# A change to a kernel

A Trainium2 kernel in raw Bass. Each change is traced through the code before it is run; then its result is given, and at the end why.

## The inputs

From the reference program:

~~~python
kernel_name = 'mk_xattn_ffn_d2_seqx_r8_2e4a65'
~~~

The reference program's inputs, by name, type and shape:

~~~text
x: float32 [16, 128, 128]
ctx_768: float32 [16, 128, 96]
L0_xattn_wq: float32 [128, 128]
L0_xattn_bq: float32 [128]
L0_xattn_wk: float32 [96, 128]
L0_xattn_bk: float32 [128]
L0_xattn_wv: float32 [96, 128]
L0_xattn_bv: float32 [128]
L0_xattn_wo: float32 [128, 128]
L0_xattn_bo: float32 [128]
L0_ffn_gate_w: float32 [8, 128]
L0_ffn_We: float32 [8, 128, 128]
L1_xattn_Wq: float32 [128, 1024]
L1_xattn_Wk: float32 [96, 1024]
L1_xattn_Wv: float32 [96, 1024]
L1_xattn_Wo: float32 [1024, 128]
L1_xattn_bo: float32 [128]
L1_xattn_q_down: float32 [128, 32]
L1_xattn_q_up: float32 [32, 1024]
L1_xattn_q_alpha: float32 [1]
L1_xattn_k_down: float32 [96, 32]
L1_xattn_k_up: float32 [32, 1024]
L1_xattn_k_alpha: float32 [1]
L1_xattn_v_down: float32 [96, 32]
L1_xattn_v_up: float32 [32, 1024]
L1_xattn_v_alpha: float32 [1]
L1_xattn_o_down: float32 [1024, 32]
L1_xattn_o_up: float32 [32, 128]
L1_xattn_o_alpha: float32 [1]
L1_xattn_Wk_ipa: float32 [96, 1024]
L1_xattn_Wv_ipa: float32 [96, 1024]
L1_ffn_router_w1: float32 [128, 128]
L1_ffn_router_w2: float32 [128, 16]
L1_ffn_w1: float32 [16, 128, 256]
L1_ffn_w2: float32 [16, 128, 256]
L1_ffn_w3: float32 [16, 256, 128]
~~~

## The kernel

This version passes the check below. Parts that the changes do not touch are left out, as marked.

~~~python
from contextlib import ExitStack
import concourse.bass as bass
from concourse import mybir
F32 = mybir.dt.float32
BF16 = mybir.dt.bfloat16
I32 = mybir.dt.int32
ALU = mybir.AluOpType
ACT = mybir.ActivationFunctionType
X = mybir.AxisListType.X
B, S, D = 16, 128, 128
C = 96
H = 16
D0 = D // H
D1 = 64
ID = H * D1
# ... lines 16 to 23 left out
CH = 4
NCH = H // CH
BANK = 512
def named(make, prefix, names):
    return type(prefix, (), {name: make(f"{prefix}_{name}") for name in names.split()})
def after(eng, sem, value):
    if not isinstance(value, int) or value >= 1:
        eng.wait_ge(sem, value)
def there(b):
    return not isinstance(b, int) or 0 <= b < B
# ... lines 34 to 49 left out
def build_program(nc, T, out):
    with ExitStack() as ctx:
        def sb(name, shape, dt=F32):
            return ctx.enter_context(nc.sbuf_tensor(name, shape, dt))
        def sem(name):
            return ctx.enter_context(nc.semaphore(name))
        bank = [ctx.enter_context(nc.psum_tensor(f"bank{n}", [128, BANK], F32)) for n in range(8)]
        MAXB = bank[0]
        SCB = bank[1:3]
        OB = bank[3:5]
        PB = bank[5:7]
        TB = bank[7]
        def blocks(b_, rows=128):
            return b_[0:rows, :].rearrange("p (g n) -> p g n", g=CH)
        ident = sb("ident", [128, 128])
        ident_bf = sb("ident_bf", [128, 128], BF16)
        pick = sb("pick", [H, H, 128], BF16)
# ... lines 67 to 74 left out
        class Arena:
# ... lines 76 to 78 left out
            def again(self):
                self.at = 0
            def take(self, shape, dt=F32):
                rows, dims = shape[0], shape[1:]
                n = 1
                for d in dims:
                    n *= d
                words = n if dt in (F32, I32) else n // 2
                assert self.at + words <= self.size, (self.at + words, self.size)
                flat = self.tile[0:rows, self.at:self.at + words]
                self.at += words
                if dt != F32:
                    flat = flat.bitcast(dt)
                letters = "abcde"[:len(dims)]
                return flat.rearrange(f"p ({' '.join(letters)}) -> p {' '.join(letters)}",
                                      **dict(zip(letters, dims)))
        early = Arena("early", 15872)
        late = Arena("late", 11776)
        wide = Arena("wide", 8192)
        ctx_in = sb("ctx_in", [128, 2, C])
        xn = sb("xn", [128, 2, D])
        xT = sb("xT", [128, 2, 128])
        cT = sb("cT", [C, 2, 128])
        qT = sb("qT", [128, 2, 128])
        q_bf = sb("q_bf", [128, 2, 128], BF16)
        kT = wide.take([128, 2, H, S])
        x_bf = sb("x_bf", [128, 2, 128], BF16)
# ... lines 106 to 115 stand in the diff
        negmaxT = sb("negmaxT", [128, 2, 128], BF16)
        pT = sb("pT", [128, 2, CH, 128])
        rsum = sb("rsum", [128, 2, H])
        o = wide.take([128, 2, ID])
        oT = wide.take([128, 2, 8, 128])
        attn1_slots = late.at
        wq0 = early.take([D, D])
        wk0 = early.take([C, D])
        bq0 = sb("bq0", [128, 1])
# ... lines 125 to 131 stand in the diff
        we = early.take([D, E0, D])
        lower = sb("lower", [128, E0, E0])
        ys = early.take([128, 2, E0, D])
        ysum = sb("ysum", [128, 2, D])
        attn0_end, early.at = early.at, 0
        xn0 = early.take([128, B, D])
        xT0 = early.take([128, B, 128])
        lg = early.take([128, B, E0])
        beat = early.take([128, B, E0, E0])
        tie = early.take([128, B, E0, E0])
        nbeat = early.take([128, B, E0])
        top0 = early.take([128, B])
        ew = early.take([128, B, E0])
        wsum = early.take([128, B])
# ... lines 146 to 152 stand in the diff
        mT = late.take([C, H, D])
        wv1 = late.take([C, ID])
        wo1 = late.take([128, 8, D])
        bo1 = sb("bo1", [1, D])
        alpha = sb("alpha", [128, 4])
        ipa_k = late.take([D, B, H * IPA])
        ipa_v = sb("ipa_v", [H * IPA, B, D])
        ipa_s = sb("ipa_s", [128, 2, H, IPA])
        ipa_max = sb("ipa_max", [128, 2, H])
        ipa_sum = sb("ipa_sum", [128, 2, H])
        ipa_pT = sb("ipa_pT", [H * IPA, 2, 128])
        late_end, late.at = late.at, 0
        down = late.take([128, 3, RANK])
        down_o = late.take([128, 8, RANK])
        up = late.take([RANK, 3, ID])
        up_o = late.take([RANK, D])
        ctx_ipa = late.take([B * IPA, C])
        assert late.at <= attn1_slots
        late.at = late_end
        wki, wvi = o[0:C, 0, :], o[0:C, 1, :]
        wq1T, ipa_v_rows = oT[:, 0, :, :], oT[:, 1, :, :]
        wk1T = kT[:, 1, 0:8, 0:C]
        ipa_kT, ipa_vT = (kT[:, 0, 8 * n:8 * n + 8, :].rearrange("p c (b t j) -> p c b t j", b=B, t=2) for n in (0, 1))
        early.again()
        rw1 = early.take([D, D])
        rw2 = early.take([D, E1])
        rw2_wide = early.take([D, 8 * (D + E1)])
        ew1 = early.take([D, 4, F1])
        ew2 = early.take([D, 4, F1])
        ew3 = early.take([128, 4, F1 // 128, D])
        count_i = early.take([128, 128], I32)
        count = early.take([128, 128])
        eo_all = early.take([128, B, EG, D])
        xn_all = early.take([128, B, D])
        late.again()
        xgT = late.take([D, B, E1, CAP])
        hs = late.take([128, 2, 2, 512])
        late_mark = late.at
        oh_bf = late.take([128, 2, EG, 128], BF16)
        late.at = late_mark
        sg = late.take([128, 2, 512])
        xT4, hT4 = pT, oT
        oh = kT
        wide.again()
        ohw = wide.take([128, B, EG, 128])
        probs = sb("probs", [128, 2, 128])
        ex_max = sb("ex_max", [128, 2, 1])
        ex_sum = sb("ex_sum", [128, 2, 1])
        top = sb("top", [128, 2, CAP])
        top_at = sb("top_at", [128, 2, CAP], mybir.dt.uint32)
        top_at_f = sb("top_at_f", [128, 2, CAP])
        slot_at = sb("slot_at", [128, B, EG])
# ... lines 205 to 211 stand in the diff
        A = named(sem, "a", "ctx_in xn tr xc_T qk qm km v q_sb k_sb v_sb q_bf k_bf smax maxed negT negT_sb "
                            "score exp pv rsum o oTr oT_sb proj x_new stats")
        F = named(sem, "f", "gate_tr gateT lower xn tr xT logit step ex slot y ys0 ys1 ysum x_new stats")
        W = named(sem, "w", "turned downT alpha zeros made taken out back")
        Z = named(sem, "z", "ctx_in xn tr xc_T x_bf k0 k1 k2 k3 v0 v1 k0_sb k1_sb k2_sb k3_sb v0_sb v1_sb k_bf "
                            "smax maxed negT negT_sb score exp pv rsum o oTr0 oTr1 oT_sb proj x_new stats "
                            "ipa_score ipa_step ipa_sub ipa_exp ipa_p ipa_turn ipa_pT")
        R = named(sem, "r", "wide count xn tr xT hid h logit step ex turned slot")
        G = named(sem, "g", "xn row turned oh got xg")
        X1 = named(sem, "x", "w0 w1 w2 w3 gv silu h eo eo_act eo_dve")
        w_in = (X1.w0, X1.w1, X1.w2, X1.w3)
        Y = named(sem, "y", "sum x_new stored")
        FOLDS = 19
        def fold_bank(s):
            return OB[s] if s < 2 else bank[(6, 7, 0, 5)[(s - 2) % 4]]
        def engines_meet(eng, n):
            eng.drain().then_inc(phase_end, 1)
            eng.wait_ge(phase_end, 5 * n)
        def act_exp(act, Z, keys, width, b, j):
            act.wait_ge(Z.score, b * NCH + j + 1)
            after(act, Z.pv, b * NCH + j - 1)
            act.activation(pT[0:keys, j % 2, :, :], blocks(SCB[j % 2], keys), ACT.Exp,
                           scale=float(width) ** -0.5).then_inc(Z.exp, 1)
        def dve_max(dve, Z, f, j, column, keys):
            dve.wait_ge(Z.smax, f * NCH + j + 1)
            after(dve, Z.negT, f)
            dve.tensor_reduce(negmax[:, column:column + CH], blocks(MAXB)[:, :, 0:keys], X, ALU.max,
                              negate=True).then_inc(Z.maxed, 1)
        def dve_negmaxT(dve, Z, f, uf, width):
            dve.wait_ge(Z.negT, f + 1)
            dve.tensor_copy(negmaxT[0:width, uf, :], TB[0:width, 0:128]).then_inc(Z.negT_sb, 1)
        def dve_xn(dve, Z, b, u):
            dve.tensor_scalar(xn[:, u, :], x_all[:, b, :], mv[:, b, 0:1], rstd[:, b, :],
                              ALU.subtract, ALU.mult).then_inc(Z.xn, 1)
        def dve_residual(dve, Z, t, add):
            dve.tensor_tensor(x_all[:, t, :], add, x_all[:, t, :], ALU.add).then_inc(Z.x_new, 1)
# ... lines 248 to 250 left out
        def pe_transpose_in(pe, Z, to, f, uf, freed):
            pe.wait_ge(Z.xn, f + 1)
            pe.wait_ge(Z.ctx_in, f + 1)
            after(pe, Z.v_sb, freed)
            pe.transpose(to[:, 0:128], xn[:, uf, :], ident[:, :])
            pe.transpose(to[0:C, 128:256], ctx_in[:, uf, :], ident[:, :]).then_inc(Z.tr, 1)
# ... lines 257 to 260 left out
        def pool_ctx(pool, Z, b, u):
            after(pool, Z.tr, b - 1)
            pool.tensor_copy(ctx_in[:, u, :], ctx_all[:, b, :]).then_inc(Z.ctx_in, 1)
        def experts(eng, first, body):
            first(0, 0, 0)
            with eng.Fori(0, EG - 1) as i:
                for q in range(4):
                    body(i * 4 + q, i, q)
            for q in range(4):
                body(E1 - 4 + q, EG - 1, q)
        def rw2_of(b):
            return rw2_wide[:, 128 * (b % 8):128 * (b % 8) + 128]
        def eo_got(q, half, n):
            return bank[4 + 2 * (q % 2) + half][32 * n:32 * n + 32, 0:2 * D].rearrange("p (k d) -> p k d", k=2)
        def eo_rows(g, q, half, n):
            return eo_all[32 * q:32 * q + 32, :, :, :].rearrange("p (h k n) g d -> p h n g k d", h=2, k=2)[:, half, n, g, :, :]
        @block.sync
        def _(sp):
            def load(first, end, x_done, ctx_done):
                sp.dma_start(x_all[:, first:end, :], T["x"][first:end, :, :].rearrange("b s d -> s b d")).then_inc(x_done, 16)
                sp.dma_start(ctx_all[:, first:end, :], T["ctx_768"][first:end, :, :].rearrange("b s c -> s b c"))\
                    .then_inc(ctx_done, 16)
            load(0, 2, got.x0, got.ctx0)
            sp.dma_start(wq0[:, :], T["L0_xattn_wq"]).then_inc(got.attn0, 16)
            sp.dma_start(wk0[:, :], T["L0_xattn_wk"]).then_inc(got.attn0, 16)
            for bias, name in ((bq0, "L0_xattn_bq"), (bk0, "L0_xattn_bk")):
# ... lines 287 to 293 stand in the diff
            sp.dma_start(we[:, :, :], T["L0_ffn_We"].rearrange("e d m -> d e m")).then_inc(got.ffn0, 16)
            for w, name in ((wq1, "Wq"), (wk1, "Wk"), (wv1, "Wv")):
                sp.dma_start(w[:, :], T["L1_xattn_" + name]).then_inc(got.attn1, 16)
            sp.dma_start(wo1[:, :, :], T["L1_xattn_Wo"].rearrange("(c p) n -> p c n", p=128)).then_inc(got.attn1, 16)
            sp.dma_start(bo1[:, :], T["L1_xattn_bo"].rearrange("(a n) -> a n", a=1)).then_inc(got.attn1, 16)
            for n, name in enumerate("qkvo"):
                sp.dma_start(alpha[:, n:n + 1], T[f"L1_xattn_{name}_alpha"].rearrange("(a n) -> a n", a=1)
                             .broadcast_to((128, 1))).then_inc(got.attn1, 16)
            for n, (name, rows) in enumerate((("q", D), ("k", C), ("v", C))):
                sp.dma_start(down[0:rows, n, :], T[f"L1_xattn_{name}_down"]).then_inc(got.attn1, 16)
                sp.dma_start(up[:, n, :], T[f"L1_xattn_{name}_up"]).then_inc(got.attn1, 16)
            sp.dma_start(down_o[:, :, :], T["L1_xattn_o_down"].rearrange("(c p) r -> p c r", p=128)).then_inc(got.attn1, 16)
            sp.dma_start(up_o[:, :], T["L1_xattn_o_up"]).then_inc(got.attn1, 16)
            sp.dma_start(ctx_ipa[:, :], T["ctx_768"][:, ORG:S, :].rearrange("b j c -> b j c")).then_inc(got.attn1, 16)
            sp.dma_start(wki[:, :], T["L1_xattn_Wk_ipa"]).then_inc(got.attn1, 16)
            sp.dma_start(wvi[:, :], T["L1_xattn_Wv_ipa"]).then_inc(got.attn1, 16)
            engines_meet(sp, 1)
            sp.wait_ge(W.taken, FOLDS)
            sp.dma_start(ipa_v_dram.rearrange("b r c n -> (b r) c n"), ipa_v_rows[:, :, :]).then_inc(W.out, 16)
            sp.wait_ge(W.out, 16)
            for c in range(8):
                sp.dma_start(ipa_v[8 * c:8 * c + 8, :, :], ipa_v_dram[:, :, c, :].rearrange("b r n -> r b n"))\
                    .then_inc(W.back, 16)
            engines_meet(sp, 2)
            sp.dma_start(rw1[:, :], T["L1_ffn_router_w1"]).then_inc(got.route, 16)
            sp.dma_start(rw2[:, :], T["L1_ffn_router_w2"]).then_inc(got.route, 16)
            def expert_weights(e, q):
                for slot, w in ((ew1, "L1_ffn_w1"), (ew2, "L1_ffn_w2")):
                    sp.dma_start(slot[:, q, :], T[w][e, :, :]).then_inc(w_in[q], 16)
                sp.dma_start(ew3[:, q, :, :], T["L1_ffn_w3"].rearrange("e (c p) n -> e p c n", p=128)[e, :, :, :])\
# ... lines 324 to 338 left out
        def _(pool):
            pool.memset(minus_half[:, :], -0.5).then_inc(made.consts, 1)
            pool.memset(ident[:, :], 0.0).then_inc(made.ident, 1)
            pool.memset(ident_bf[:, :], 0.0).then_inc(made.ident, 1)
            pool.wait_ge(made.ident, 2)
            for m in (ident, ident_bf):
                pool.affine_select(out=m[:, :], in_=m[:, :], compare_op=ALU.not_equal, fill=1.0, base=0,
                                   pattern=[[-1, 128]], channel_multiplier=1).then_inc(made.ident, 1)
            pool.memset(ones_row[:, :], 1.0).then_inc(made.ident, 1)
            pool.memset(hmask[:, :], 1.0).then_inc(made.hmask, 1)
            for base, way in ((0, 1), (D0 - 1, -1)):
                pool.wait_ge(made.hmask, 1 if way == 1 else 2)
                pool.affine_select(out=hmask[:, :], in_=hmask[:, :], compare_op=ALU.is_ge, fill=0.0, base=base,
                                   pattern=[[-D0 * way, H]], channel_multiplier=way).then_inc(made.hmask, 1)
            pool.memset(negmax[:, :], 0.0).then_inc(made.consts, 1)
# ... lines 354 to 361 left out
            pool.memset(pick[:, :, :], 0.0).then_inc(made.pick, 1)
            pool.wait_ge(made.pick, 1)
            pool.affine_select(out=pick[:, :, :], in_=pick[:, :, :], compare_op=ALU.not_equal, fill=1.0,
                               base=0, pattern=[[-1, H], [0, 128]], channel_multiplier=1).then_inc(made.pick, 1)
# ... lines 366 to 380 left out
            pool.wait_ge(W.made, 19)
# ... lines 382 to 393 left out
            pool.memset(rw2_wide[:, :], 0.0).then_inc(R.wide, 1)
            pool.iota(count_i[:, :], [[1, 128]], base=0, channel_multiplier=0).then_inc(R.count, 1)
            pool.wait_ge(R.count, 1)
            pool.tensor_copy(count[:, :], count_i[:, :]).then_inc(R.count, 1)
            pool.wait_ge(got.route, 32)
            pool.wait_ge(R.wide, 1)
            pool.tensor_copy(rw2_wide[:, :].rearrange("p (b n) -> p b n", b=8)[:, :, 0:E1],
                             rw2[:, :].unsqueeze(1).broadcast_to((D, 8, E1))).then_inc(R.wide, 1)
            rstds(4, 0, B - 2)
            rstds(4, B - 2, B)
            engines_meet(pool, 3)
            def body(b, u):
                pool.wait_ge(R.tr, 4)
                after(pool, G.got, b - 1)
                pool.tensor_copy(xn[:, u, :], xn_all[:, b, :]).then_inc(G.xn, 1)
            body(0, 0)
            body(1, 1)
            with pool.Fori(0, B // 2 - 1) as i:
                body(i * 2 + 2, 0)
                body(i * 2 + 3, 1)
            engines_meet(pool, 4)
# ... lines 415 to 423 stand in the diff
                    dve.bn_aggr(mv[:, b, :], stats[:, b, :]).then_inc(ln.mv, 1)
                dve.wait_ge(ln.mv, (n - 1) * B + end)
                dve.tensor_scalar(veps[:, first:end], mv[:, first:end, 1], EPS, None, ALU.add).then_inc(ln.veps, 1)
            def first_statistics(first, end, loaded):
                dve.wait_ge(loaded, 16)
                for b in range(first, end):
                    dve_stats(dve, ln, b)
                variances(ln.stats, 1, first, end)
            first_statistics(0, 2, got.x0)
            dve.wait_ge(ln.rstd, 1)
            dve_xn(dve, A, 0, 0)
            dve.wait_ge(got.attn0, 16 * 8)
            dve.wait_ge(made.consts, 2)
# ... lines 437 to 447 stand in the diff
                    first_statistics(2, B, got.x)
                if there(t):
                    norm(t, uo)
                if there(f):
                    dve.wait_ge(A.q_sb, f + 1)
                    dve.tensor_tensor(qm[:, uo, :, :], qT[:, uo, :].unsqueeze(1).broadcast_to((128, H, 128)),
# ... lines 454 to 463 stand in the diff
                if there(f):
                    dve_max(dve, A, f, 0, 0, S)
                if there(t):
                    dve_stats(dve, A, t)
                if there(f):
                    for j in range(1, NCH):
                        dve_max(dve, A, f, j, CH * j, S)
                    dve_negmaxT(dve, A, f, uo, H)
                if isinstance(b, int) and b == 0:
                    dve.wait_ge(ln.rstd, 2)
                if there(b + 2):
                    dve_xn(dve, A, b + 2, u)
            pipelined(dve, body, lambda: variances(A.stats, 2, 0, B - 2))
            variances(A.stats, 2, B - 2, B)
            engines_meet(dve, 1)
            dve.wait_ge(F.gate_tr, 1)
            dve.tensor_copy(gateT[:, :], TB[:, 0:E0]).then_inc(F.gateT, 1)
            dve.wait_ge(F.lower, 2)
            for b in range(B):
                if b in (0, B - 2):
                    dve.wait_ge(ln.rstd, 3 if b == 0 else 4)
                dve.tensor_scalar(xn0[:, b, :], x_all[:, b, :], mv[:, b, 0:1], rstd[:, b, :],
                                  ALU.subtract, ALU.mult).then_inc(F.xn, 1)
# ... lines 487 to 494 left out
            step(dve.tensor_copy(lg[:, :, :], PB[0][:, 0:B * E0].rearrange("p (b e) -> p b e", b=B)))
            step(dve.tensor_reduce(top0[:, :], lg[:, :, :], X, ALU.max))
            step(dve.tensor_tensor(ew[:, :, :], lg[:, :, :], top0[:, :].unsqueeze(2).broadcast_to(each), ALU.subtract))
            mine = lg[:, :, :].unsqueeze(3).broadcast_to(pairs)
            other = lg[:, :, :].unsqueeze(2).broadcast_to(pairs)
            step(dve.tensor_tensor(tie[:, :, :, :], other, mine, ALU.is_ge))
            step(dve.tensor_tensor(tie[:, :, :, :], tie[:, :, :, :], lower[:, :, :].unsqueeze(1).broadcast_to(pairs),
                                   ALU.mult))
            step(dve.tensor_tensor(beat[:, :, :, :], other, mine, ALU.is_gt))
            step(dve.tensor_tensor(beat[:, :, :, :], beat[:, :, :, :], tie[:, :, :, :], ALU.max))
            step(dve.tensor_reduce(nbeat[:, :, :], beat[:, :, :, :], X, ALU.add))
            dve.wait_ge(F.ex, 1)
            step(dve.scalar_tensor_tensor(ew[:, :, :], nbeat[:, :, :], 1.5, ew[:, :, :], ALU.is_lt, ALU.mult))
            step(dve.tensor_reduce(wsum[:, :], ew[:, :, :], X, ALU.add))
            step(dve.reciprocal(wsum[:, :], wsum[:, :]))
            step(dve.tensor_tensor(ffn_w[:, :, :], ew[:, :, :], wsum[:, :].unsqueeze(2).broadcast_to(each), ALU.mult))
            def body(b, u):
                t, half = b - 1, E0 // 2
                if there(b):
                    dve.wait_ge(F.y, b + 1)
                    dve.tensor_tensor(ys[:, u, half:E0, :], blocks((SCB, OB)[u][1]),
                                      ffn_w[:, b, half:E0].unsqueeze(2).broadcast_to((128, half, D)), ALU.mult)\
# ... lines 517 to 520 left out
                if there(b):
                    dve.wait_ge(F.ys1, b + 1)
                    dve.wait_ge(F.ys0, 4 * b + 4)
                    dve.tensor_reduce(ysum[:, u, :], ys[:, u, :, :].rearrange("p e d -> p d e"), X, ALU.add)\
# ... lines 525 to 540 left out
            def norm(b, u, j):
                dve.wait_ge(Z.pv, b * NCH + j + 1)
                got_o = OB[j % 2][:, 0:CH * (D1 + 1)].rearrange("p (h d) -> p h d", h=CH)
                sums = rsum[:, u, CH * j:CH * j + CH]
                dve.reciprocal(sums, got_o[:, :, D1]).then_inc(Z.rsum, 1)
                dve.wait_ge(Z.rsum, b * NCH + j + 1)
                dve.tensor_tensor(o[:, u, CH * D1 * j:CH * D1 * (j + 1)].rearrange("p (h d) -> p h d", h=CH),
                                  got_o[:, :, 0:D1], sums.unsqueeze(2).broadcast_to((128, CH, D1)), ALU.mult)\
                    .then_inc(Z.o, 1)
            def ipa_scores(f, uf):
                dve.wait_ge(Z.ipa_score, f + 1)
                sc = TB[:, 0:H * IPA].rearrange("p (h j) -> p h j", h=H)
                dve.tensor_reduce(ipa_max[:, uf, :], sc, X, ALU.max).then_inc(Z.ipa_step, 1)
                dve.wait_ge(Z.ipa_step, f * 3 + 1)
                dve.tensor_tensor(ipa_s[:, uf, :, :], sc, ipa_max[:, uf, :].unsqueeze(2).broadcast_to((128, H, IPA)),
                                  ALU.subtract).then_inc(Z.ipa_sub, 1)
            def ipa_norm(f, uf):
                dve.wait_ge(Z.ipa_exp, f + 1)
                dve.tensor_reduce(ipa_sum[:, uf, :], ipa_s[:, uf, :, :], X, ALU.add).then_inc(Z.ipa_step, 1)
                dve.wait_ge(Z.ipa_step, f * 3 + 2)
                dve.reciprocal(ipa_sum[:, uf, :], ipa_sum[:, uf, :]).then_inc(Z.ipa_step, 1)
                dve.wait_ge(Z.ipa_step, f * 3 + 3)
                dve.tensor_tensor(ipa_s[:, uf, :, :], ipa_s[:, uf, :, :],
                                  ipa_sum[:, uf, :].unsqueeze(2).broadcast_to((128, H, IPA)), ALU.mult)\
                    .then_inc(Z.ipa_p, 1)
            def body(b, u):
# ... lines 567 to 569 left out
                if there(f):
                    ipa_scores(f, uo)
                    dve.wait_ge(Z.k0, f + 1)
                    dve.tensor_copy(kT[:, uo, 0:4, 0:ORG], blocks(PB[0])[:, :, 0:ORG]).then_inc(Z.k0_sb, 1)
                if there(b):
                    norm(b, u, 0)
                if there(f):
                    dve.wait_ge(Z.k2, f + 1)
                    dve.tensor_copy(kT[:, uo, 8:12, 0:ORG], blocks(PB[0])[:, :, 0:ORG]).then_inc(Z.k2_sb, 1)
                    ipa_norm(f, uo)
                if there(t):
                    dve.wait_ge(Z.proj, t + 1)
                    dve_residual(dve, Z, t, TB[:, 0:D])
# ... lines 583 to 586 left out
                if there(f):
                    dve.wait_ge(Z.v0, f + 1)
                    dve.tensor_copy(v1[0:ORG, uo, 0:8, 0:D1], PB[0][0:ORG, :].rearrange("p (h d) -> p h d", h=8))\
# ... lines 590 to 592 left out
                if there(f):
                    dve_max(dve, Z, f, 1, CH, ORG)
                    dve_max(dve, Z, f, 2, 2 * CH, ORG)
                    dve.wait_ge(Z.ipa_turn, f + 1)
                    dve.tensor_copy(ipa_pT[:, uo, :], TB[0:H * IPA, 0:128]).then_inc(Z.ipa_pT, 1)
                    dve_max(dve, Z, f, 3, 3 * CH, ORG)
                if there(b):
                    norm(b, u, 2)
                if there(f):
                    dve_negmaxT(dve, Z, f, uo, H)
# ... lines 603 to 607 left out
            for b in range(B):
                if b in (0, B - 2):
                    dve.wait_ge(ln.rstd, 7 if b == 0 else 8)
                dve.tensor_scalar(xn_all[:, b, :], x_all[:, b, :], mv[:, b, 0:1], rstd[:, b, :],
                                  ALU.subtract, ALU.mult).then_inc(R.xn, 1)
            steps = 0
            def ready():
                nonlocal steps
                after(dve, R.step, steps - 1)
# ... lines 617 to 621 left out
            for t in range(2):
                dve.wait_ge(R.ex, t + 1)
                ready()
                dve.tensor_reduce(ex_sum[:, t, :], probs[:, t, :], X, ALU.add).then_inc(R.step, 1)
            for t in range(2):
                ready()
                dve.reciprocal(ex_sum[:, t, :], ex_sum[:, t, :]).then_inc(R.step, 1)
            for t in range(2):
                ready()
                dve.tensor_scalar(probs[:, t, :], probs[:, t, :], ex_sum[:, t, :], None, ALU.mult).then_inc(R.step, 1)
# ... lines 632 to 646 left out
            for t in range(2):
                ready()
                dve.tensor_reduce(ex_sum[:, t, :], top[:, t, :], X, ALU.add).then_inc(R.step, 1)
            for t in range(2):
                ready()
                dve.tensor_scalar(ex_sum[:, t, :], ex_sum[:, t, :], 1e-9, None, ALU.add).then_inc(R.step, 1)
            for t in range(2):
                ready()
                dve.reciprocal(ex_sum[:, t, :], ex_sum[:, t, :]).then_inc(R.step, 1)
            for t in range(2):
                ready()
                dve.tensor_scalar(top[:, t, :], top[:, t, :], ex_sum[:, t, :], None, ALU.mult).then_inc(R.step, 1)
# ... lines 659 to 666 left out
            def body(b, u):
                after(dve, G.turned, b - 1)
# ... lines 669 to 677 left out
            def gated(e, g, q):
                for c in range(2):
                    dve.wait_ge(X1.silu, 2 * e + c + 1)
                    dve.tensor_tensor(hs[:, q % 2, c, :], sg[:, c, :], bank[2 * c + 1][:, :], ALU.mult)\
                        .then_inc(X1.h, 1)
            def body(e, g, q):
                if there_expert(e + 1):
                    gated(e + 1, g, q + 1)
                for k in range(EG):
                    dve.tensor_scalar(ohw[:, e, k, :], count[:, :], slot_at[:, e, k:k + 1],
                                      slot_w[:, e, k:k + 1], ALU.is_equal, ALU.mult)
# ... lines 689 to 695 left out
            with dve.Fori(0, B // 2) as i:
                for u in range(2):
                    b = i * 2 + u
                    dve.wait_ge(Y.sum, b + 1)
                    dve.tensor_tensor(x_all[:, b, :], bank[u][:, 0:D], x_all[:, b, :], ALU.add).then_inc(Y.x_new, 1)
        @block.scalar
        def _(act):
            act.preload_act_table(ACT.Exp)
            act.wait_ge(got.attn0, 16 * 8)
            act.wait_ge(made.hmask, 3)
            def body(b, u):
                f, uf = b + 1, 1 - u
                if there(f):
                    act_transposed_in(act, A, PB[1], f, uf)
                if there(b):
                    act_exp(act, A, S, D0, b, 0)
                if there(f):
                    act.wait_ge(A.qk, f + 1)
                    act.activation(qT[:, uf, :], PB[0][:, 0:128], ACT.Identity, bias=bq0[:, :])\
                        .then_inc(A.q_sb, 1)
                    act.activation(q_bf[:, uf, :], PB[0][:, 0:128], ACT.Identity, bias=bq0[:, :])\
                        .then_inc(A.q_bf, 1)
                    act.activation(kT[:, uf, 0, :], PB[0][:, 128:256], ACT.Identity, bias=bk0[:, :])\
                        .then_inc(A.k_sb, 1)
                    act.wait_ge(A.k_sb, f + 1)
                    for h in range(H):
                        if h == 8 and there(b):
                            act_exp(act, A, S, D0, b, 1)
                        ins = act.activation(km_bf[:, uf, h, :], kT[:, uf, 0, :], ACT.Copy, scale=hmask[:, h:h + 1])
                        if h % CH == CH - 1:
                            ins.then_inc(A.km, 1)
                elif there(b):
                    act_exp(act, A, S, D0, b, 1)
                if there(b):
                    act_exp(act, A, S, D0, b, 2)
                    act_exp(act, A, S, D0, b, 3)
# ... lines 732 to 737 left out
            for n, rows in enumerate((D, C, C)):
                act.activation(downT[:, n, 0:rows], blocks(PB[0], RANK)[:, n, 0:rows], ACT.Copy,
# ... lines 740 to 743 left out
            def take(s):
                act.wait_ge(W.made, s + 1)
                got_w = fold_bank(s)
                if s < 2:
                    to, got_w = wq1T[:, 4 * s:4 * s + 4, :], blocks(got_w)
                elif s < 4:
                    to = wk1T[:, 4 * (s - 2):4 * (s - 2) + 4, :]
                    got_w = got_w[:, 0:4 * C].rearrange("p (c k) -> p c k", c=4)
                elif s < 6:
                    to, got_w = wv1[:, 512 * (s - 4):512 * (s - 4) + 512], got_w[0:C, :]
                elif s < 8:
                    to, got_w = wo1[:, 4 * (s - 6):4 * (s - 6) + 4, :], blocks(got_w)
                elif s < 12:
                    n = s - 8
                    to = mT[:, :, :].rearrange("c (n g t) d -> c n t g d", n=2, t=2)[:, n // 2, n % 2, :, :]
                    got_w = blocks(got_w, C)
                elif s == 12:
                    to, got_w = ctx_ipaT[:, :], got_w[0:C, 0:B * IPA]
                elif s < 15:
                    if s == 13:
                        act.wait_ge(W.zeros, 2)
                    to, got_w = (ipa_kT, ipa_vT)[s - 13], got_w[:, :].rearrange("p (c b j) -> p c b j", c=8, b=B)
                    act.activation(to[0:64, :, :, 0, :], got_w[0:64, :, :, :], ACT.Copy)
                    to, got_w = to[64:128, :, :, 1, :], got_w[64:128, :, :, :]
                elif s < 17:
                    n = s - 15
                    to = ipa_k[:, :, 32 * n:32 * n + 32].rearrange("p b (c r) -> p c b r", c=4)
                    got_w = got_w[:, :].rearrange("p (c b r) -> p c b r", c=4, b=B)
                else:
                    to, got_w = ipa_v_rows[:, 4 * (s - 17):4 * (s - 17) + 4, :], blocks(got_w)
                act.activation(to, got_w, ACT.Copy).then_inc(W.taken, 1)
            take(0)
            take(1)
            for n in range(4):
                act.wait_ge(F.tr, n + 1)
                act.activation(xT0[:, 4 * n:4 * n + 4, :], blocks((TB, MAXB)[n % 2]), ACT.Copy).then_inc(F.xT, 1)
# ... lines 780 to 785 left out
            for b in range(B):
                act.wait_ge(F.y, b + 1)
                after(act, F.ysum, b - 1)
                for e in range(E0 // 2):
                    act.activation(ys[:, b % 2, e, :], blocks((SCB, OB)[b % 2][0])[:, e, :], ACT.Copy,
# ... lines 791 to 794 left out
            def body(b, u):
                f, t, uo = b + 1, b - 1, 1 - u
                if there(f):
                    act_transposed_in(act, Z, TB, f, uo)
# ... lines 799 to 802 left out
                if there(t):
                    for half, done in enumerate((Z.oTr0, Z.oTr1)):
                        act.wait_ge(done, t + 1)
                        act.activation(oT[:, uo, 4 * half:4 * half + 4, :], blocks(PB[half]), ACT.Copy)\
                            .then_inc(Z.oT_sb, 1)
                if there(b):
                    act_exp(act, Z, ORG, D1, b, 1)
                if there(f):
# ... lines 811 to 813 left out
                    for n, (done, copied, other) in enumerate(((Z.k1, Z.k1_sb, Z.k0_sb), (Z.k3, Z.k3_sb, Z.k2_sb))):
                        act.wait_ge(done, f + 1)
                        act.activation(kT[:, uo, 8 * n + 4:8 * n + 8, 0:ORG], blocks(PB[1])[:, :, 0:ORG], ACT.Copy)\
# ... lines 817 to 819 left out
                        after(act, Z.smax, (f - 1) * NCH)
# ... lines 821 to 824 left out
                if there(f):
                    act.wait_ge(Z.v1, f + 1)
                    act.activation(v1[0:ORG, uo, 8:16, 0:D1], PB[1][0:ORG, :].rearrange("p (h d) -> p h d", h=8),
# ... lines 828 to 841 left out
            def body(b, u):
                t = b - 1
                if there(b):
                    act.wait_ge(G.turned, b + 1)
                    after(act, G.got, b - 1)
# ... lines 847 to 859 left out
            def silus(e, g, q):
                for c in range(2):
                    act.wait_ge(X1.gv, 2 * e + c + 1)
                    after(act, X1.h, 2 * e + c - 1)
# ... lines 864 to 875 left out
        def _(pe):
            pe.wait_ge(made.ident, 5)
            pe.wait_ge(got.attn0, 16 * 8)
            def maxima(f, uf, j):
                pe.wait_ge(A.km, f * NCH + j + 1)
                after(pe, A.maxed, f * NCH + j)
                pe.matmul(blocks(MAXB), q_bf[:, uf, :], km_bf[:, uf, CH * j:CH * j + CH, :],
                          start=True, stop=True).then_inc(A.smax, 1)
            def scores(b, u, j):
                if isinstance(b, int) and b == 0:
                    pe.wait_ge(made.pick, 2)
                if j == 0:
                    pe.wait_ge(A.negT_sb, b + 1)
                    pe.wait_ge(A.qm, b + 1)
                    pe.wait_ge(A.k_sb, b + 1)
                after(pe, A.exp, b * NCH + j - 1)
                for g in range(CH):
                    h = CH * j + g
                    to = blocks(SCB[j % 2])[:, g, :]
                    pe.matmul(to, pick[0:H, h, :], negmaxT[0:H, u, :], start=True, stop=False)
                    mm = pe.matmul(to, kT[:, u, 0, :], qm[:, u, h, :], start=False, stop=True)
                mm.then_inc(A.score, 1)
# ... lines 898 to 913 stand in the diff
                if there(f):
# ... lines 915 to 920 stand in the diff
                    pe.matmul(PB[0][:, 0:128], wq0[:, :], xT[:, uo, :], start=True, stop=True)
                    pe.matmul(PB[0][:, 128:256], wk0[:, :], cT[:, uo, :], start=True, stop=True).then_inc(A.qk, 1)
                    pe.matmul(PB[1][:, 0:D], cT[:, uo, :], wv0[:, :], start=True, stop=True).then_inc(A.v, 1)
# ... lines 924 to 934 stand in the diff
                if there(f):
                    maxima(f, uo, 0)
                if there(b):
                    scores(b, u, 2)
                if there(f):
                    maxima(f, uo, 1)
                if there(b):
                    values(b, u, 1)
                if there(f):
                    maxima(f, uo, 2)
                if there(b):
                    scores(b, u, 3)
                if there(f):
                    maxima(f, uo, 3)
                if there(b):
                    values(b, u, 2)
                if there(f):
                    after(pe, A.x_new, f - 1)
                    pe.wait_ge(A.maxed, f * NCH + NCH)
                    pe.matmul(TB[0:H, 0:128], negmax[:, 0:H], ident_bf[:, :], start=True, stop=True)\
                        .then_inc(A.negT, 1)
# ... lines 956 to 960 left out
            pe.transpose(TB[:, 0:E0], gate_in[:, :], ident[0:E0, 0:E0]).then_inc(F.gate_tr, 1)
            pe.wait_ge(got.attn1, 16 * 20)
            for n, rows in enumerate((D, C, C)):
                mm = pe.transpose(PB[0][0:RANK, 128 * n:128 * n + rows], down[0:rows, n, :], ident[0:rows, 0:rows])
            mm.then_inc(W.turned, 1)
            for n in range(2):
                for c in range(4):
                    mm = pe.transpose(blocks(SCB[n], RANK)[:, c, :], down_o[:, 4 * n + c, :], ident[:, :])
                mm.then_inc(W.turned, 1)
            def turned_weights(n, w, part, rows, to):
                for c in range(4):
                    block_c = slice(128 * (4 * n + c), 128 * (4 * n + c) + 128)
                    pe.matmul(to[:, rows * c:rows * c + rows], w[:, block_c], ident[0:rows, 0:rows], start=True, stop=False)
# ... lines 974 to 976 left out
            def fold(s):
# ... lines 978 to 984 left out
                elif s < 6:
                    part = slice(512 * (s - 4), 512 * (s - 4) + 512)
                    pe.matmul(to[0:C, :], ident[0:C, 0:C], wv1[:, part], start=True, stop=False)
                    mm = pe.matmul(to[0:C, :], downT[:, 2, 0:C], up[:, 2, part], start=False, stop=True)
                elif s < 8:
                    for c in range(4):
                        n = 4 * (s - 6) + c
                        pe.matmul(blocks(to)[:, c, :], ident[:, :], wo1[:, n, :], start=True, stop=False)
                        mm = pe.matmul(blocks(to)[:, c, :], downT[:, 3 + n, :], up_o[:, :], start=False, stop=True)
                elif s < 12:
                    n = s - 8
                    rows = slice(D1 * (n % 2), D1 * (n % 2) + D1)
                    for g in range(CH):
                        c = CH * (n // 2) + g
                        mm = pe.matmul(blocks(to, C)[:, g, :], wk1T[rows, c, :], wq1T[rows, c, :], start=True, stop=True)
                elif s == 12:
                    mm = pe.transpose(to[0:C, 0:B * IPA], ctx_ipa[:, :], ident[0:B * IPA, 0:B * IPA])
# ... lines 1002 to 1016 left out
                mm.then_inc(W.made, 1)
# ... lines 1018 to 1021 left out
            def logits(n):
                pe.wait_ge(F.xT, n + 1)
                for b in range(4 * n, 4 * n + 4):
                    mm = pe.matmul(PB[0][:, E0 * b:E0 * b + E0], xT0[:, b, :], gateT[:, :], start=True, stop=True)
                mm.then_inc(F.logit, 1)
            for n in range(4):
                pe.wait_ge(F.xn, 4 * n + 4)
                after(pe, F.xT, n - 1)
                for k in range(4):
                    mm = pe.transpose(blocks((TB, MAXB)[n % 2])[:, k, :], xn0[:, 4 * n + k, :], ident[:, :])
# ... lines 1032 to 1040 left out
            for b in range(B):
# ... lines 1042 to 1044 left out
                for half in range(2):
                    mm = pe.matmul(blocks((SCB, OB)[b % 2][half]), xT0[:, b, :], we[:, 4 * half:4 * half + 4, :],
# ... lines 1047 to 1051 left out
            def maxima(f, uf, j):
# ... lines 1053 to 1055 left out
                after(pe, Z.maxed, f * NCH + j)
                pe.matmul(blocks(MAXB)[:, :, 0:ORG], x_bf[:, uf, :], k_bf[:, uf, CH * j:CH * j + CH, 0:ORG],
                          start=True, stop=True).then_inc(Z.smax, 1)
            def scores(b, u, j):
# ... lines 1060 to 1062 left out
                after(pe, Z.exp, b * NCH + j - 1)
                for g in range(CH):
                    h = CH * j + g
                    to = blocks(SCB[j % 2], ORG)[:, g, :]
                    pe.matmul(to, pick[0:H, h, 0:ORG], negmaxT[0:H, u, :], start=True, stop=False)
                    mm = pe.matmul(to, kT[:, u, h, 0:ORG], xT[:, u, :], start=False, stop=True)
                mm.then_inc(Z.score, 1)
            def values(b, u, j):
# ... lines 1071 to 1074 left out
                after(pe, Z.o, b * NCH + j - 1)
                for g in range(CH):
                    mm = pe.matmul(OB[j % 2][:, (D1 + 1) * g:(D1 + 1) * (g + 1)], pT[0:ORG, j % 2, g, :],
                                   v1[0:ORG, u, CH * j + g, :], start=True, stop=True)
                mm.then_inc(Z.pv, 1)
            def keys(n, uf, f, done, freed_by):
                after(pe, *freed_by)
                for g in range(CH):
                    mm = pe.matmul(blocks(PB[n % 2])[:, g, 0:ORG], mT[:, CH * n + g, :], cT[:, uf, 0:ORG],
                                   start=True, stop=True)
                mm.then_inc(done, 1)
            def body(b, u):
                f, t, uo = b + 1, b - 1, 1 - u
                if there(f):
                    pe.wait_ge(Z.xn, f + 1)
                    pe.wait_ge(Z.ctx_in, f + 1)
                    after(pe, Z.negT_sb, f)
                    pe.transpose(TB[:, 0:128], xn[:, uo, :], ident[:, :])
                    pe.transpose(TB[0:C, 128:256], ctx_in[:, uo, :], ident[:, :]).then_inc(Z.tr, 1)
                if there(b):
                    scores(b, u, 0)
                if there(t):
# ... lines 1097 to 1099 left out
                    for half, done in enumerate((Z.oTr0, Z.oTr1)):
                        for c in range(4):
                            n = 4 * half + c
                            mm = pe.transpose(blocks(PB[half])[:, c, :], o[:, uo, 128 * n:128 * n + 128], ident[:, :])
# ... lines 1104 to 1106 left out
                if there(f):
                    pe.wait_ge(Z.xc_T, 2 * f + 2)
                    pe.matmul(TB[:, 0:H * IPA], xT[:, uo, :], ipa_k[:, f, :], start=True, stop=True)\
                        .then_inc(Z.ipa_score, 1)
                    if there(t):
                        pe.wait_ge(Z.oT_sb, 2 * t + 2)
# ... lines 1113 to 1119 left out
                if there(t):
                    pe.wait_ge(Z.oT_sb, 2 * t + 2)
                    if there(f):
                        pe.wait_ge(Z.ipa_sub, f + 1)
                    for c in range(8):
                        pe.matmul(TB[:, 0:D], oT[:, uo, c, :], wo1[:, c, :], start=(c == 0), stop=False)
                    if isinstance(t, int) and t == 0:
                        pe.wait_ge(W.back, 16 * 8)
                    pe.matmul(TB[:, 0:D], ipa_pT[:, uo, :], ipa_v[:, t, :], start=False, stop=False)
                    pe.matmul(TB[:, 0:D], ones_row[:, :], bo1[:, :], start=False, stop=True).then_inc(Z.proj, 1)
                if there(b):
                    scores(b, u, 2)
                if there(f):
                    maxima(f, uo, 0)
                    for n, (done, freed) in enumerate(((Z.v0, Z.k2_sb), (Z.v1, Z.k3_sb))):
                        pe.wait_ge(freed, f + 1)
                        pe.matmul(PB[n][0:ORG, :], cT[:, uo, 0:ORG], wv1[:, 512 * n:512 * n + 512],
# ... lines 1137 to 1143 left out
                if there(f):
                    maxima(f, uo, 2)
                    after(pe, Z.x_new, f - 1)
                    pe.wait_ge(Z.ipa_p, f + 1)
                    pe.matmul(TB[0:H * IPA, 0:128], ipa_s[:, uo, :, :].rearrange("p h j -> p (h j)"), ident[:, :],
# ... lines 1149 to 1152 left out
                if there(f):
                    pe.wait_ge(Z.maxed, f * NCH + NCH)
                    pe.wait_ge(Z.ipa_pT, f + 1)
                    pe.matmul(TB[0:H, 0:128], negmax[:, 0:H], ident_bf[:, :], start=True, stop=True).then_inc(Z.negT, 1)
# ... lines 1157 to 1161 left out
            def turn(n):
                pe.wait_ge(R.xn, 4 * n + 4)
                after(pe, R.xT, n - 1)
                for k in range(4):
                    mm = pe.transpose(blocks(bank[n % 2])[:, k, :], xn_all[:, 4 * n + k, :], ident[:, :])
                mm.then_inc(R.tr, 1)
            turn(0)
            for n in range(4):
# ... lines 1170 to 1172 left out
                after(pe, R.h, n - 1)
# ... lines 1174 to 1181 left out
            ident4 = ident[:, :].rearrange("p (b g q) -> p q b g", b=8, g=EG)
# ... lines 1183 to 1189 left out
            def body(b, u):
                t = b - 1
                if there(b):
                    pe.wait_ge(G.row, b + 1)
                    after(pe, G.oh, b - 1)
# ... lines 1195 to 1198 left out
                if there(t):
                    pe.wait_ge(G.oh, t + 1)
                    pe.wait_ge(G.xn, t + 1)
                    after(pe, G.xg, t - 1)
# ... lines 1203 to 1211 left out
            def inner(e, g, q):
                pe.wait_ge(w_in[q % 4], 48 * (g + q // 4 + 1))
                for c in range(2):
                    after(pe, X1.h, 2 * e + c - 1)
# ... lines 1216 to 1233 left out
            for b in range(B):
                after(pe, Y.x_new, b - 1)
# ... lines 1236 to 1253 left out
~~~

## The check

Each version is built for the chip and then run in the instruction-level simulator with its race detector on. The run must end, and the outputs must be finite and agree with the reference within bounds. A version can fail by a data race, a semaphore race, a deadlock, NaN or inf, wrong values, a read of memory that it has not written, or a refusal by the build. The simulator fills memory that was never written with NaN and refuses most reads of bytes that still belong to an earlier tile.

## Change 1, to the kernel above

~~~diff
--- before.py
+++ after.py
@@ -106,10 +106,8 @@
         k_bf = late.take([128, 2, H, 128], BF16)
         qm = early.take([128, 2, H, 128])
         km_bf = early.take([128, 2, H, 128], BF16)
-        vm = early.take([128, 2, 2, 8, 136])
+        v0 = early.take([128, 2, H, D0 + 1])
         attn0_slots = early.at
-        o0T = sb("o0T", [64, 2, 2, 128])
-        rsum0 = sb("rsum0", [64, 2, 2, 128])
         hmask = sb("hmask", [128, H])
         v1 = late.take([128, 2, H, D1 + 1])
         negmax = sb("negmax", [128, 128], BF16)
@@ -125,7 +123,7 @@
         bk0 = sb("bk0", [128, 1])
         wv0 = early.take([C, D])
         bv0 = early.take([128, D])
-        wo0 = early.take([64, 2, D])
+        wo0 = early.take([D, D])
         bo0 = sb("bo0", [1, D])
         gate_in = sb("gate_in", [E0, D])
         gateT = early.take([D, E0])
@@ -146,7 +144,6 @@
         ffn_w = early.take([128, B, E0])
         downT = early.take([RANK, 3 + 8, 128])
         ctx_ipaT = early.take([C, B * IPA])
-        assert early.at <= attn0_slots
         early.at = attn0_end
         wq1 = late.take([D, ID])
         wk1 = late.take([C, ID])
@@ -205,7 +202,7 @@
         slot_w = sb("slot_w", [128, B, EG])
         ipa_v_dram = nc.dram_tensor("ipa_v_scratch", (B, 2 * IPA, 8, D), F32, kind="Internal").ap()
         block = ctx.enter_context(nc.Block())
-        made = named(sem, "made", "consts ident pick hmask vm")
+        made = named(sem, "made", "consts ident pick hmask v_ones")
         got = named(sem, "got", "x0 x ctx0 ctx attn0 ffn0 attn1 ipa route stored")
         ln = named(sem, "ln", "stats mv veps rstd")
         phase_end = sem("phase_end")
@@ -287,7 +284,7 @@
                 sp.dma_start(bias[:, :], T[name].rearrange("(p a) -> p a", a=1)).then_inc(got.attn0, 16)
             sp.dma_start(wv0[:, :], T["L0_xattn_wv"]).then_inc(got.attn0, 16)
             sp.dma_start(bv0[:, :], T["L0_xattn_bv"].rearrange("(a n) -> a n", a=1).broadcast_to((128, D))).then_inc(got.attn0, 16)
-            sp.dma_start(wo0[:, :, :], T["L0_xattn_wo"].rearrange("(a p) n -> p a n", a=2)).then_inc(got.attn0, 16)
+            sp.dma_start(wo0[:, :], T["L0_xattn_wo"]).then_inc(got.attn0, 16)
             sp.dma_start(bo0[:, :], T["L0_xattn_bo"].rearrange("(a n) -> a n", a=1)).then_inc(got.attn0, 16)
             load(2, B, got.x, got.ctx)
             sp.dma_start(gate_in[:, :], T["L0_ffn_gate_w"]).then_inc(got.ffn0, 16)
@@ -415,9 +412,7 @@
             engines_meet(pool, 5)
         @block.vector
         def _(dve):
-            dve.memset(vm[:, :, :, :, :], 0.0).then_inc(made.vm, 1)
-            dve.wait_ge(made.vm, 1)
-            dve.memset(vm[:, :, :, :, 64:64 + D0], 1.0).then_inc(made.vm, 1)
+            dve.memset(v0[:, :, :, D0:D0 + 1], 1.0).then_inc(made.v_ones, 1)
             def variances(stats_done, n, first, end):
                 dve.wait_ge(stats_done, end)
                 for b in range(first, end):
@@ -437,11 +432,13 @@
             dve.wait_ge(made.hmask, 3)
             def norm(t, ut):
                 dve.wait_ge(A.pv, t * NCH + NCH)
-                dve.reciprocal(rsum0[:, ut, :, :], OB[ut][64:128, 0:256].rearrange("p (a n) -> p a n", a=2))\
-                    .then_inc(A.rsum, 1)
+                got_o = OB[ut][:, 0:H * (D0 + 1)].rearrange("p (h d) -> p h d", h=H)
+                dve.reciprocal(rsum[:, ut, :], got_o[:, :, D0]).then_inc(A.rsum, 1)
                 dve.wait_ge(A.rsum, t + 1)
-                dve.tensor_tensor(o0T[:, ut, :, :], OB[ut][0:64, 0:256].rearrange("p (a n) -> p a n", a=2),
-                                  rsum0[:, ut, :, :], ALU.mult).then_inc(A.o, 1)
+                dve.tensor_tensor(o[:, ut, 0:D].rearrange("p (h d) -> p h d", h=H), got_o[:, :, 0:D0],
+                                  rsum[:, ut, :].unsqueeze(2).broadcast_to((128, H, D0)), ALU.mult).then_inc(A.o, 1)
+                dve.wait_ge(A.oTr, t + 1)
+                dve.tensor_copy(oT[:, ut, 0, :], OB[ut][:, 256:384]).then_inc(A.oT_sb, 1)
             def body(b, u):
                 f, t, uo = b + 1, b - 1, 1 - u
                 if isinstance(b, int) and b == 0:
@@ -454,10 +451,8 @@
                                       hmask[:, :].unsqueeze(2).broadcast_to((128, H, 128)), ALU.mult)\
                         .then_inc(A.qm, 1)
                     dve.wait_ge(A.v, f + 1)
-                    dve.tensor_tensor(vm[:, uo, :, :, 0:D0],
-                                      PB[1][:, 0:D].rearrange("p (a h d) -> p a h d", a=2, h=8),
-                                      bv0[:, :].rearrange("p (a h d) -> p a h d", a=2, h=8), ALU.add)\
-                        .then_inc(A.v_sb, 1)
+                    dve.tensor_tensor(v0[:, uo, :, 0:D0], PB[1][:, 0:D].rearrange("p (h d) -> p h d", h=H),
+                                      bv0[:, :].rearrange("p (h d) -> p h d", h=H), ALU.add).then_inc(A.v_sb, 1)
                 if there(t):
                     dve.wait_ge(A.proj, t + 1)
                     dve_residual(dve, A, t, TB[:, 0:D])
@@ -898,16 +893,13 @@
             def values(b, u, j):
                 pe.wait_ge(A.exp, b * NCH + j + 1)
                 if isinstance(b, int) and b == 0:
-                    pe.wait_ge(made.vm, 2)
+                    pe.wait_ge(made.v_ones, 1)
                 if j == 0:
                     pe.wait_ge(A.v_sb, b + 1)
-                    after(pe, A.o, b - 1)
-                half = j // 2
-                for g in range(CH):
-                    h = CH * (j % 2) + g
-                    own = vm[:, u, half, :, :].rearrange("p h c -> p (h c)")[:, 128 * h:128 * h + 128]
-                    mm = pe.matmul(OB[u][:, half * 128:half * 128 + 128], own, pT[:, j % 2, g, :],
-                                   start=(h == 0), stop=(h == 7))
+                    after(pe, A.oT_sb, b - 1)
+                for h in range(CH * j, CH * j + CH):
+                    mm = pe.matmul(OB[u][:, (D0 + 1) * h:(D0 + 1) * (h + 1)], pT[:, j % 2, h % CH, :], v0[:, u, h, :],
+                                   start=True, stop=True)
                 mm.then_inc(A.pv, 1)
             def body(b, u):
                 f, t, uo = b + 1, b - 1, 1 - u
@@ -915,6 +907,9 @@
                     pe_transpose_in(pe, A, PB[1], f, uo, f)
                 if there(b):
                     scores(b, u, 0)
+                if there(t):
+                    pe.wait_ge(A.o, t + 1)
+                    pe.transpose(OB[uo][:, 256:384], o[:, uo, 0:D], ident[:, :]).then_inc(A.oTr, 1)
                 if there(f):
                     pe.wait_ge(A.xc_T, 2 * f + 2)
                     after(pe, A.km, f * NCH)
@@ -924,11 +919,10 @@
                 if there(b):
                     scores(b, u, 1)
                 if there(t):
-                    pe.wait_ge(A.o, t + 1)
+                    pe.wait_ge(A.oT_sb, t + 1)
                     if there(f):
                         after(pe, A.negT_sb, f)
-                    for half in range(2):
-                        pe.matmul(TB[:, 0:D], o0T[:, uo, half, :], wo0[:, half, :], start=(half == 0), stop=False)
+                    pe.matmul(TB[:, 0:D], oT[:, uo, 0, :], wo0[:, :], start=True, stop=False)
                     pe.matmul(TB[:, 0:D], ones_row[:, :], bo0[:, :], start=False, stop=True).then_inc(A.proj, 1)
                 if there(b):
                     values(b, u, 0)
~~~

### Trace

1. The hunks, in order.
 - Allocation: `vm` becomes `v0 = early.take([128, 2, H, D0 + 1])`; `o0T` and `rsum0` go.
 - `wo0` becomes `early.take([D, D])`.
 - `assert early.at <= attn0_slots` goes.
 - Semaphore `made.vm` becomes `made.v_ones`.
 - The load of `wo0` is one plain DMA on `got.attn0`.
 - The DVE memsets become one memset of the ones column of `v0`.
 - `norm` uses `OB[ut]`, `rsum`, `o`, `oT`, waits `A.oTr`, increments `A.oT_sb`.
 - The `v0` write with `bv0` replaces the `vm` write.
 - PE `values` writes 17 columns per head of `OB[u]` and waits `made.v_ones` and `A.oT_sb`.
 - PE gains a transpose into `OB[uo][:, 256:384]`; the projection reads `oT` and `wo0`.

2. Shapes. With H = 16 and D0 = 8, a head takes 9 columns, so the heads fill 16·9 = 144 columns of `OB[u]`. The transpose uses columns 256 to 383. The two ranges are disjoint inside one 512-column bank. Each head is a single matmul with `start=True, stop=True`. The Trainium skill's PSUM page says that such a first matmul clears bits, not data, so the earlier heads in the bank survive. `pT[:, j % 2, h % CH, :]` has keys on partitions and queries free, so the output has queries on partitions. Column 8 of each head holds the sum, because `v0[..., D0]` is 1.0. The arithmetic is right.

3. Does `values` overwrite a bank still in use? For b = 0 and 1, `after(pe, A.oT_sb, b - 1)` asks for nothing, and the banks are fresh. For b = 2 it asks for `A.oT_sb` ≥ 1, and the copy for t = 0 is the last reader of `OB[0]`. For b = 15 it asks for 14, the copy of t = 13 out of `OB[1]`. The transpose for t waits `A.o` ≥ t+1, after both reads in `norm`. The bank is handed over cleanly.

4. Can the new wait in `norm` lock up? In the body with b = 1, DVE does `norm(0)`: it waits `A.pv` ≥ 4, gives `A.o` = 1, then waits `A.oTr` ≥ 1. PE reaches the transpose after `pe_transpose_in` for f = 2 and `scores(1, u, 0)`. Those need `A.xn` ≥ 3, `A.v_sb` ≥ 2, `A.qm` ≥ 2 and `A.negT_sb` ≥ 2, all from the DVE body with b = 0, before `norm(0)`. `A.exp` ≥ 3 comes from ACT's body 0. No cycle appears in the printed lines. At the tail, b = 16 has only t = 15, and the same pair of waits serves it.

5. New names. `rsum` is [128, 2, H] and is allocated before use. `A.oTr`, `A.oT_sb`, `A.o` and `A.rsum` are in the `A` list. `made.v_ones` is incremented once and awaited at 1. `got.attn0` still counts eight DMAs of 16. Each DVE instruction has one tensor input from PSUM at most. These operands are legal.

6. `o` and `oT` now work in layer 0. Who else touches those bytes then? The alias line is `wki, wvi = o[0:C, 0, :], o[0:C, 1, :]`. The sync queue issues `sp.dma_start(wki[:, :], T["L1_xattn_Wk_ipa"])` and the same for `wvi` before `engines_meet(sp, 1)`. Everything from the `we` load to there is printed, and it holds no wait on any layer-0 progress. In the diff's part of that queue there is no wait either.

7. Does anything order those DMAs with `norm`? DVE's new write is `o[:, ut, 0:D]`, 128 partitions, columns 0 to 127 of slot `ut`. `wki` covers partitions 0 to 95, columns 0 to 1023 of slot 0; `wvi` the same of slot 1. DVE's printed waits before `norm(0)` include `got.x0`, `got.attn0`, `made`, `ln` and `A` counts, none on `got.attn1`. PE's `pe.wait_ge(got.attn1, 16 * 20)` comes only after its attention body. So the DMA write and the DVE write of t = 0, 2, ..., 14 to the same bytes of slot 0 are unordered, and those of t = 1, 3, ..., 15 against `wvi` too. PE's new transpose read of `o[:, uo, 0:D]` is equally unordered with the DMA. This is a data race on every schedule, as nothing in semaphores separates them. In the version before, `norm` wrote `o0T`, a buffer of its own, so `o` was free for the prefetch.

8. What would the values be? If the DMAs land early, `norm` replaces columns 0 to 127 of `wki` and `wvi`, and the IPA folds read attention outputs as weights. The numbers would be wrong as well.

9. `oT` has the aliases `wq1T` and `ipa_v_rows`, among others. `take(0)` writes `wq1T` on ACT after `W.made`, which comes from PE after the attention phase. PE's meeting lines there are left out, but its projections read `oT` earlier in its own order. No further fault is claimed.

10. The removed assert: what did it guard? New `attn0_slots` is 4096 (`qm`) + 2048 (`km_bf`) + 2·16·9 = 288, that is 6432 words. The overlay takes `xn0` 2048, `xT0` 2048, and, with E0 = 8 as the two halves of CH imply, `lg` 128, `beat` 1024, `tie` 1024, `nbeat` 128, `top0` 16, `ew` 128, `wsum` 16, `ffn_w` 128: 6688 in all. `downT` adds 11·128 = 1408, reaching 8096. That is past 6432, so the overlay enters the weights.

11. Which weights? `wq0`, `wk0`, `wv0`, `bv0`, `wo0` occupy 128 words each from 6432 to 7072; they are dead after layer 0's attention. `gateT` is 7072 to 7080 and `we` is 7080 to 8104. `downT` at 6688 to 8096 covers both on its RANK partitions. `gateT` is written by DVE after `F.gate_tr`, and ACT writes `downT` in the same phase; `logits` reads `gateT` and the expert matmuls read `we`. `we` was loaded by DMA before. So live weights are damaged, and the ACT write to `gateT`'s bytes against DVE's write shows no order in the printed lines. This is a second fault, met later.

12. Weighing. The build has no longer an assert to raise, and the `early` growth is negative. The earliest fault is the prefetch DMA into `o` against `norm` and the PE transpose in layer 0, certain whatever the timing because no semaphore joins them. The `downT` overlap follows, and wrong values would come after either. The forecast is that the race detector stops the run with a data race on `o`.

Verdict before the run: it fails with a data race (chance of passing: 3 in 100).

### Result

The version failed with a data race.

~~~text
RaceCondition: Single-core race (core 0)
WRITE(wide) without proper synchronization with prior op WRITE(wide) that updates got_attn1 to 304, but this WRITE only waited on got_attn1 >= 0. The prior op is SDMA packets on HWDGE queue of SP (qSPDynamicHW) engines 0,1,2,3,4,5,6,7,8,9,10,11,12,13,14,15 (#32 on engine 0).
Prior Instruction I-84 :  SP DMACopy out=[dt.float32@wide_set+4096:[[8192, 96], [1, 1024]]] in=[dt.float32@in_L1_xattn_Wk_ipa_dram_set:[[1024, 96], [1, 1024]]] queue=qSPDynamicHW mode=Copy oob_is_err=True cce_op=AluOpType.bypass single_packet=False ant_dge_precooked=True  update:S[got_attn1]+=16
Current Instruction I-465 : DVE TensorTensor wait:S[a_rsum]>=1 out=[dt.float32@wide_set+4096:[[8192, 128], [1, 128]]] in=[dt.float32@bank3_set:[[512, 128], [9, 16], [1, 8]], dt.float32@rsum_set:[[32, 128], [1, 16], [0, 8]]] op=AluOpType.mult  update:S[a_o]++1
~~~

## Trying a fix

Steps 6 and 7 found it: I-84, the `wki` load raising `got_attn1` to 304 = 16·19, and I-465, `norm`'s write, share `o` slot 0 in `wide`. Layer 0 needs its own `o0`. Steps 10 and 11 hold too: restore the assert and pad the slots past `ctx_ipaT`.

~~~diff
--- before.py
+++ after.py
@@ -108,4 +108,6 @@
         km_bf = early.take([128, 2, H, 128], BF16)
         v0 = early.take([128, 2, H, D0 + 1])
+        o0 = early.take([128, 2, D])
+        early.take([128, 2048])
         attn0_slots = early.at
         hmask = sb("hmask", [128, H])
@@ -145,4 +147,5 @@
         downT = early.take([RANK, 3 + 8, 128])
         ctx_ipaT = early.take([C, B * IPA])
+        assert early.at <= attn0_slots
         early.at = attn0_end
         wq1 = late.take([D, ID])
@@ -436,5 +439,5 @@
                 dve.reciprocal(rsum[:, ut, :], got_o[:, :, D0]).then_inc(A.rsum, 1)
                 dve.wait_ge(A.rsum, t + 1)
-                dve.tensor_tensor(o[:, ut, 0:D].rearrange("p (h d) -> p h d", h=H), got_o[:, :, 0:D0],
+                dve.tensor_tensor(o0[:, ut, :].rearrange("p (h d) -> p h d", h=H), got_o[:, :, 0:D0],
                                   rsum[:, ut, :].unsqueeze(2).broadcast_to((128, H, D0)), ALU.mult).then_inc(A.o, 1)
                 dve.wait_ge(A.oTr, t + 1)
@@ -910,5 +913,5 @@
                 if there(t):
                     pe.wait_ge(A.o, t + 1)
-                    pe.transpose(OB[uo][:, 256:384], o[:, uo, 0:D], ident[:, :]).then_inc(A.oTr, 1)
+                    pe.transpose(OB[uo][:, 256:384], o0[:, uo, :], ident[:, :]).then_inc(A.oTr, 1)
                 if there(f):
                     pe.wait_ge(A.xc_T, 2 * f + 2)
~~~

No prefetch touches `o0`, and `A.o` and `A.oTr` order its write, read and reuse. The slots now end at 6432 + 256 + 2048 = 8736, above the overlay's 8096 + 64 = 8160 and below the original 10496, so the arena still fits. `oT` stays shared; its folds come after the attention, likely behind the meeting in left-out lines. That is the main risk left. Chance of passing: 90 in 100.

The patched version passed the check.

The run confirms the patched version, which was not run on a chip. The patch cures the race and adds no wait. No run tested the pad and the assert alone. "Steps 10 and 11 hold too" is too wide: step 11's "covers both" fails, as `downT` ends at 8096 and `we` at 8104. The pad costs 2048 words, where 1472 would do. Loading `wki` and `wvi` after the first meeting would likely serve too (not run, and PE's meeting stands in left-out lines), but gives up their prefetch during layer 0's attention.

## Why change 1 failed

The deciding rule comes from the code and the message: a write by a DMA of the sync queue and an engine's write to one address that no semaphore orders are a race. The kernel before the change was safe because `norm` wrote `o0T`, a tile of its own.

A chip would be harmed too (not run): if the load lands first, as issue order makes likely, attention output replaces columns 0 to 127 of the IPA weights; if it lands between `norm` and the transpose, weights replace attention output. The Trainium skill's page "Trainium Architecture — The Big Picture" says that engines run in parallel and synchronize only through semaphores.

The trace in hindsight. The forecast was right. Steps 6 and 7 decided it, and the message confirms the pair for slot 0.

Step 1 is false in "17 columns per head": the slice is `D0 + 1` = 9 columns, as step 2 counts.

Step 12 is false in "no longer an assert to raise": `take` still asserts `self.at + words <= self.size`, and `assert late.at <= attn1_slots` stands.

Step 11 is false in "covers both": `downT` ends at 8096 and `we` at 8104. It also rests on left-out lines: the printed `downT` write, n = 0 to 2, ends at 7040, before `gateT` at 7072. The folds read `downT[:, 3 + n, :]`, so left-out lines likely write the rest.

Step 10's sums hold, but its listing stops before `ctx_ipaT`, 64 more words, so the overlay ends at 8160. The printed `take` for s = 12 writes `ctx_ipaT[:, :]`, which covers the last 8 words of `we`, 8096 to 8104; its order against the matmuls that read `we` rests on left-out lines. No run settles this second fault; the patched version lacks it, since its slots end at 8736 and the restored assert holds.

To carry over. When a change moves a phase's scratch data into an existing tile, list every alias of that tile and check whether a DMA issued earlier, without a wait, prefetches into those bytes for a later phase.
